# A change to a kernel

A Trainium2 kernel in raw Bass. Each change is traced through the code before it is run; then its result is given, and at the end why.

## The inputs

From the reference program:

~~~python
kernel_name = 'mk_prb_d1_jaxref_r4_a417ac'
_drawn_inputs = setup_inputs
def setup_inputs(seed: int=0):
    np.random.seed(seed)
    _w = jnp.asarray
    def _L0_attn_setup():
        import jax, jax.numpy as jnp
        import numpy as np
        D_MODEL = 256
        N_HEAD = 16
        HEAD_DIM = D_MODEL // N_HEAD
        key = jax.random.key(seed)
        k1, k2, k3 = jax.random.split(key, 3)
        x = jax.random.normal(k1, (2, 512, D_MODEL), dtype=jnp.float32)
        w_in = jax.random.normal(k2, (3 * D_MODEL, D_MODEL), dtype=jnp.float32) * (1.0 / np.sqrt(D_MODEL))
        w_out = jax.random.normal(k3, (D_MODEL, D_MODEL), dtype=jnp.float32) * (1.0 / np.sqrt(D_MODEL))
        return {'x': x, 'w_in': w_in, 'w_out': w_out}
    _L0_attn_in = _L0_attn_setup()
    def _L0_ffn_setup():
        import jax, jax.numpy as jnp
        import numpy as np
        DIM = 256
        def _reference_tuple_inner(x, W_r, W_k, W_v, mu_r, mu_k):
            B, T, C = x.shape
            x_prev = jnp.concatenate([jnp.zeros((B, 1, C), x.dtype), x[:, :-1, :]], axis=1)
            xr = mu_r * x + (1.0 - mu_r) * x_prev
            xk = mu_k * x + (1.0 - mu_k) * x_prev
            r = jax.nn.sigmoid(jnp.einsum('btc,dc->btd', xr, W_r))
            k = jnp.einsum('btc,dc->btd', xk, W_k)
            k_act = jnp.square(jax.nn.relu(k))
            out = r * jnp.einsum('btc,dc->btd', k_act, W_v)
            new_state = x[:, -1, :]
            return (out, new_state)
        key = jax.random.key(seed)
        ks = jax.random.split(key, 6)
        B, T, C = (8, 512, DIM)
        x = jax.random.normal(ks[0], (B, T, C), dtype=jnp.float32)
        s = 1.0 / np.sqrt(C)
        W_r = jax.random.uniform(ks[1], (C, C), jnp.float32, -s, s)
        W_k = jax.random.uniform(ks[2], (C, C), jnp.float32, -s, s)
        W_v = jax.random.uniform(ks[3], (C, C), jnp.float32, -s, s)
        mu_r = jax.random.uniform(ks[4], (C,), jnp.float32)
        mu_k = jax.random.uniform(ks[5], (C,), jnp.float32)
        return {'x': x, 'W_r': W_r, 'W_k': W_k, 'W_v': W_v, 'mu_r': mu_r, 'mu_k': mu_k}
    _L0_ffn_in = _L0_ffn_setup()
    _d = {'L0_attn_x': _L0_attn_in['x'], 'L0_attn_w_in': _L0_attn_in['w_in'], 'L0_attn_w_out': _L0_attn_in['w_out'], 'L0_ffn_W_r': _L0_ffn_in['W_r'], 'L0_ffn_W_k': _L0_ffn_in['W_k'], 'L0_ffn_W_v': _L0_ffn_in['W_v'], 'L0_ffn_mu_r': _L0_ffn_in['mu_r'], 'L0_ffn_mu_k': _L0_ffn_in['mu_k']}
    _x0 = _d['L0_attn_x']
    _d['L0_attn_x'] = jax.random.normal(jax.random.fold_in(jax.random.key(seed), 1), (2, 2048, 256), dtype=_x0.dtype)
    del _x0
    return _d
def setup_inputs(seed=0):
    import zlib
    import numpy as np
    out = dict(_drawn_inputs(seed))
    spreads = {}
    factors = {'L0_ffn_W_r': 3.308, 'L0_ffn_mu_r': 6.652}
    for name, (base, spread) in spreads.items():
        noise = np.random.default_rng([zlib.crc32(name.encode()), seed]).standard_normal(out[name].shape)
        drawn = base * np.exp(spread * noise) if base else spread * noise
        out[name] = jnp.asarray(drawn.astype(out[name].dtype))
    for name, factor in factors.items():
        out[name] = (out[name] * factor).astype(out[name].dtype)
    return out
~~~

## The kernel

This version passes the check below. Parts that the changes do not touch are left out, as marked.

~~~python
from contextlib import ExitStack
import concourse.bass as bass
from concourse import mybir
F32 = mybir.dt.float32
BF16 = mybir.dt.bfloat16
F32R = mybir.dt.float32r
ALU = mybir.AluOpType
ACT = mybir.ActivationFunctionType
AX_X = mybir.AxisListType.X
P = 128
B, T, C = 2, 2048, 256
H, HD = 16, 16
SCALE = 0.25
EPS = 1e-5
CC = C // P
CH = 512
NCH = T // CH
SUB = CH // P
# ... lines 19 to 57 left out
def piece(f):
# ... lines 59 to 61 left out
    return u, j, s, pc, (CH if pc < u else P * (s + 1))
# ... lines 63 to 69 left out
def weighed_columns(u, kt, part):
    q0 = first_query(u, kt)
    if kt == 0 or q0 >= CH // 2:
        return (q0, CH) if part == 1 else None
    return (q0, CH // 2) if part == 0 else (CH // 2, CH)
# ... lines 75 to 101 left out
    at, bank = uses.index((what, which)), bank_of(what, which, G)
# ... lines 103 to 109 left out
def build(nc, x, w_in_t, w_r_t, w_k_t, w_v_t, w_out_t, mu_rk, out):
    parts_d = nc.dram_tensor("parts_d", [2, 2 * B, C, T], F32, kind="Internal").ap()
    vpad_d = nc.dram_tensor("vpad_d", [B * NG, P, NT, GH * HW], F32, kind="Internal").ap()
    ffn_d = nc.dram_tensor("ffn_d", [B * T, C], F32, kind="Internal").ap()
    with ExitStack() as whole:
        ident = whole.enter_context(nc.sbuf_tensor("ident", [P, P], F32))
        w_out_sb = whole.enter_context(nc.sbuf_tensor("w_out_sb", [P, CC, C], F32))
        consts_ready = whole.enter_context(nc.semaphore("consts_ready"))
        ops = Operands(nc, whole, parts_d, vpad_d)
# ... lines 119 to 130 left out
        def sem(name):
            return ctx.enter_context(nc.semaphore(name))
# ... lines 133 to 145 left out
class Operands:
    def __init__(self, nc, ctx, parts_d, vpad_d):
        def sb(name, shape, dt=F32):
            return ctx.enter_context(nc.sbuf_tensor(name, shape, dt))
        def sem(name):
            return ctx.enter_context(nc.semaphore(name))
        self.LOADS = len(Q_PARTS) * 2 * 16
        self.q_op = sb("q_op", [P, 2, GH // 2, T], F32R)
        self.k_op = sb("k_op", [P, 2, GH // 2, T], F32R)
        self.v_sb = sb("v_sb", [P, 2, NT, GH * HW])
        self.after = sb("after", [P, 2, NT, GH, HD])
# ... lines 157 to 178 left out
        self.shift_d = nc.dram_tensor("shift_d", [2, SHIFT_PARTS, 2, GH // 2, CH], F32, kind="Internal").ap()
        self.parts_in = parts_d.rearrange("r (z b) (cc g e j d) t -> r z (b cc) g e d j t", b=B, cc=CC, g=2, e=2, j=GH // 2)
# ... lines 181 to 213 left out
    def load_scores(self, sp, i, p, half):
        cols = slice(half * (T // 2), (half + 1) * (T // 2))
        loaded = (self.front_loaded, self.back_loaded)[half][p]
        for r in range(len(Q_PARTS)):
            for e in range(2):
                rows = slice(e * HALF + r * HD, e * HALF + (r + 1) * HD)
                sp.dma_start(self.q_op[rows, p, :, cols].bitcast(F32),
# ... lines 221 to 223 left out
    def load_chunk(self, sp, c):
        cols = slice(c * CH, (c + 1) * CH)
        for r in range(len(Q_PARTS)):
            for e in range(2):
                rows = slice(e * HALF + r * HD, e * HALF + (r + 1) * HD)
                sp.dma_start(self.q_op[rows, 0, :, cols].bitcast(F32),
# ... lines 230 to 234 left out
    def place_shift(self, sp, p, u, n):
# ... lines 236 to 241 left out
        for part in range(SHIFT_PARTS):
            for e in range(2):
                row = e * HALF + ROWS + part
                sp.dma_start(self.q_op[row:row + 1, p, :, u * CH:(u + 1) * CH].bitcast(F32),
                             self.shift_d[u % 2, part, e].unsqueeze(0)).then_inc(self.shift_loaded[u % 2], 16)
# ... lines 247 to 250 left out
        values = self.v_sb[:, p].rearrange("p t (h w) -> p t h w", w=HW)
        for j in range(NT - 2, -1, -1):
            if j < NT - 2:
                pool.wait_ge(self.after_ready, n * (NT - 1) + NT - 2 - j)
            pool.tensor_tensor(self.after[:, p, j], self.after[:, p, j + 1], values[:, j + 1, :, 0:HD], ALU.add).then_inc(self.after_ready, 1)
    def score_piece(self, pe, ps_m, ring, f, p, base):
        u, j, s, pc, width = piece(f)
        pe.wait_ge(self.piece_reduced, base + f + 1 + MRING - ring)
        q0 = u * CH + s * P
        for e in (1, 0):
            rows = slice(e * HALF, e * HALF + ROWS)
            last = pe.matmul(ps_m[:, f % ring * 2 + e, 0:width], self.q_op[rows, p, j, q0:q0 + P],
                             self.k_op[rows, p, j, pc * CH:pc * CH + width], start=True, stop=(pc < u))
        if pc == u:
            for k in range(2):
                for e in (1, 0):
                    half = slice(e * HALF, (e + 1) * HALF)
                    last = pe.matmul(ps_m[:, f % ring * 2 + e, s * P + k * HALF:width], self.pick16[half, k],
                                     self.mask16[half, k, k * HALF:P], start=False, stop=(k == 1))
        last.then_inc(self.piece_ready, 1)
    def reduce_piece(self, dve, ps_m, ring, f, base):
        u, j, s, pc, width = piece(f)
        dve.wait_ge(self.piece_ready, base + f + 1)
        bank = f % ring * 2
        both = self.part_max[:, u].rearrange("p (e j s) c -> p e j s c", j=GH // 2, s=SUB)[:, :, j, s, pc]
        dve.tensor_reduce(both, ps_m[:, bank:bank + 2, 0:width], AX_X, ALU.max).then_inc(self.piece_reduced, 1)
    def max_step(self, dve, k, u, n, reduced):
        by_head = [self.shift[:, u, :, part].rearrange("p s h -> p h s") for part in range(SHIFT_PARTS)]
        if k == 0:
            dve.wait_ge(self.piece_reduced, reduced + MRING)
            dve.tensor_reduce(self.row_max[:, u].rearrange("p h s -> p (h s)"), self.part_max[:, u, :, 0:u + 2], AX_X,
                              ALU.max).then_inc(self.max_ready, 1)
        if k == 1:
            dve.wait_ge(self.max_ready, n + 1)
            dve.tensor_scalar(by_head[0].bitcast(F32R), self.row_max[:, u], -1.0, None, ALU.mult).then_inc(self.hi_ready, 1)
        if k == 2:
            dve.wait_ge(self.hi_ready, n + 1)
            dve.scalar_tensor_tensor(by_head[1], self.row_max[:, u], -1.0, by_head[0], ALU.mult,
                                     ALU.subtract).then_inc(self.shift_ready, 1)
        if k == 3:
            dve.wait_ge(self.shift_ready, n + 1)
            if n >= 2:
                dve.wait_ge(self.shift_stored, (n - 1) * (P // HW) * 16)
            dve.transpose(self.shift_t[:, u % 2], self.shift[:, u].rearrange("p s r h -> p (s r h)")).then_inc(self.shift_t_ready, 1)
    def after_piece(self, dve, f, n0, base, close):
        for u in range(NCH):
            k = f + 1 - PIECE0[u + 1]
            if k == 0 and close:
                for step in range(MAX_STEPS):
                    self.max_step(dve, step, u, n0 + u, base + PIECE0[u + 1])
            elif 0 <= k < MAX_STEPS and not (u == NCH - 1 or close):
                self.max_step(dve, k, u, n0 + u, base + PIECE0[u + 1])
def stage_tokens(nc, block, x, w_in_t, w_r_t, w_k_t, w_v_t, w_out_t, mu_rk,
                 parts_d, vpad_d, ffn_d, ident, w_out_sb, consts_ready, ops, stores):
    with ExitStack() as ctx:
        def sb(name, shape, dt=F32):
            return ctx.enter_context(nc.sbuf_tensor(name, shape, dt))
        def ps(name, shape):
            return ctx.enter_context(nc.psum_tensor(name, shape, F32))
        def sem(name):
            return ctx.enter_context(nc.semaphore(name))
        w_in_sb = sb("w_in_sb", [P, CC, 3 * C])
        w_r_sb = sb("w_r_sb", [P, CC, C])
        w_k_sb = sb("w_k_sb", [P, CC, C])
        w_v_sb = sb("w_v_sb", [P, CC, C])
        mu = sb("mu", [P, 2, CC])
        one_less_mu = sb("one_less_mu", [P, 2, CC])
        zeros = sb("zeros", [P, CC, 1])
        x_in = sb("x_in", [P, 2, SUB, C])
        stats = sb("stats", [P, SUB, 6])
        mean_var = sb("mean_var", [P, SUB, 2])
        var_eps = sb("var_eps", [P, SUB])
        root = sb("root", [P, SUB])
        inv_root = sb("inv_root", [P, SUB])
        fix = sb("fix", [P, SUB])
        rstd = sb("rstd", [P, SUB])
        xn = sb("xn", [P, SUB, C])
        xn_t = sb("xn_t", [P, CC, CH + 1])
        mixed = sb("mixed", [P, 2, CC, CH])
        parts = sb("parts", [P, 2, 2, 2 * CC, CH])
# ... lines 331 to 336 stand in the diff
        ps_m = ps("ps_pieces", [P, 2, CH])
        w_in_loaded, weights_loaded, mu_loaded = sem("w_in_loaded"), sem("weights_loaded"), sem("mu_loaded")
        x_loaded = [sem("x_loaded0"), sem("x_loaded1")]
        parts_stored, v_stored, ffn_stored, gated_ready = stores.parts_stored, stores.v_stored, stores.ffn_stored, stores.gated_ready
        setup_done, mu_ready = sem("setup_done"), sem("mu_ready")
        stats_ready, aggr_ready, var_ready = sem("stats_ready"), sem("aggr_ready"), sem("var_ready")
        root_ready, newton, rstd_ready = sem("root_ready"), sem("newton"), sem("rstd_ready")
        xn_ready, xt_ready, halo_ready, xn_t_ready = sem("xn_ready"), sem("xt_ready"), sem("halo_ready"), sem("xn_t_ready")
        prev_ready, mixed_ready = sem("prev_ready"), sem("mixed_ready")
        qk_ready, hi_ready, parts_ready = sem("qk_ready"), sem("hi_ready"), sem("parts_ready")
        v_ready, v_pad_ready = sem("v_ready"), sem("v_pad_ready")
# ... lines 348 to 353 stand in the diff
        passed = sem("passed")
        CREDIT, PARTS_STORED, FREE = stores.CREDIT, stores.PARTS, stores.FREE
        @block.sync
        def _(sp):
            def load_chunk(c):
                sp.wait_ge(parts_stored[c % 2], CREDIT + (c // 2 + 1) * PARTS_STORED)
                ops.load_chunk(sp, c)
            def batch(b, last):
                for c in range(NCH):
                    par = c % 2
                    n = b * NCH + c
                    if not (last and c == NCH - 1):
                        sp.wait_ge(ffn_ready, n * 2 + FREE)
                        sp.sem_inc(passed, 1)
                        sp.dma_start(x_in[:, 1 - par], x_tiles[n + 1]).then_inc(x_loaded[1 - par], 16)
                    if c == 1 and not last:
                        ops.place_ones(sp)
                    if c > 0 and not last:
                        load_chunk(c - 1)
                    if last and c == 0:
                        load_chunk(NCH - 1)
                        for i in range(2):
                            sp.wait_ge(v_stored[i], CREDIT + b * (NCH // 2) * SUB * 16)
                        ops.load_values(sp, 0, 0)
                    if n == B * NCH - 1:
                        ops.place_shift(sp, 0, 1, 1)
                    sp.wait_ge(v_pad_ready, (n + 1) * 2)
                    dst = vpad_d.rearrange("(b g) p t f -> b p t g f", b=B)
                    for s in range(SUB):
                        sp.dma_start(dst[b, :, c * SUB + s],
                                     v_pad[:, par, s].rearrange("p (g h) w -> p g (h w)", h=GH)).then_inc(v_stored[par], 16)
                    sp.wait_ge(parts_ready, (n + 1) * 4)
                    for part in range(2):
                        dst = parts_d[part].rearrange("(z b) (cc p) t -> b p z cc t", b=B, p=P)
                        for z in range(2):
                            sp.dma_start(dst[b, :, z, :, c * CH:(c + 1) * CH],
                                         parts[:, par, part, z * CC:(z + 1) * CC]).then_inc(parts_stored[par], 16)
                    if n == B * NCH - 2:
                        ops.place_shift(sp, 0, 0, 0)
                    sp.wait_ge(ffn_ready, n * 2 + 2 + FREE)
                    sp.dma_start(ffn_tiles[n], ffn[:, par]).then_inc(ffn_stored[par], 16)
            sp.dma_start(x_in[:, 0], x_tiles[0]).then_inc(x_loaded[0], 16)
            sp.dma_start(w_in_sb[:], w_in_t.rearrange(by_channel, p=P)).then_inc(w_in_loaded, 16)
            sp.dma_start(mu[:], mu_rk).then_inc(mu_loaded, 16)
            for w, w_sb in ((w_k_t, w_k_sb), (w_r_t, w_r_sb), (w_v_t, w_v_sb), (w_out_t, w_out_sb)):
                sp.dma_start(w_sb[:], w.rearrange(by_channel, p=P)).then_inc(weights_loaded, 16)
            for i in range(2):
                sp.sem_inc(parts_stored[i], CREDIT)
                sp.sem_inc(v_stored[i], CREDIT)
                sp.sem_inc(ffn_stored[i], CREDIT)
            sp.sem_inc(ffn_ready, FREE)
            sp.sem_inc(gate_ready, FREE)
            sp.sem_inc(gated_ready, FREE)
            sp.sem_inc(ops.piece_reduced, MRING)
            for half in range(2):
                sp.sem_inc(ops.shift_loaded[half], ops.SHIFTS)
            for b in range(B):
# ... lines 411 to 416 stand in the diff
                    n = b * NCH + c
                    if last and c == NCH - 1:
# ... lines 419 to 424 stand in the diff
                        pool.tensor_tensor(ffn[:, par, tiles], ffn[:, par, tiles], x_in[:, par, tiles],
                                           ALU.add).then_inc(ffn_ready, 1)
            pool.memset(ident[:], 0.0).then_inc(setup_done, 1)
            pool.memset(zeros[:], 0.0).then_inc(setup_done, 1)
            pool.wait_ge(setup_done, 2)
            pool.affine_select(out=ident[:], in_=ident[:], compare_op=ALU.not_equal, fill=1.0, base=0,
# ... lines 431 to 436 stand in the diff
            dve.wait_ge(x_loaded[par], 16 * loads)
            for s in range(SUB):
                dve.bn_stats(stats[:, s], x_in[:, par, s]).then_inc(stats_ready, 1)
            dve.wait_ge(stats_ready, n * SUB + SUB)
            dve.sem_inc(passed, 1)
            for s in range(SUB):
                dve.bn_aggr(mean_var[:, s], stats[:, s]).then_inc(aggr_ready, 1)
            dve.wait_ge(aggr_ready, n * SUB + SUB)
            dve.tensor_scalar(var_eps[:], mean_var[:, :, 1], EPS, None, ALU.add).then_inc(var_ready, 1)
        def normalise_tokens(dve, n, par):
            dve.wait_ge(root_ready, n + 1)
            dve.reciprocal(inv_root[:], root[:]).then_inc(newton, 1)
            dve.wait_ge(newton, n * 4 + 1)
            dve.tensor_tensor(fix[:], inv_root[:], inv_root[:], ALU.mult).then_inc(newton, 1)
            dve.wait_ge(newton, n * 4 + 2)
            dve.tensor_tensor(fix[:], fix[:], var_eps[:], ALU.mult).then_inc(newton, 1)
            dve.wait_ge(newton, n * 4 + 3)
            dve.tensor_scalar(fix[:], fix[:], -0.5, 1.5, ALU.mult, ALU.add).then_inc(newton, 1)
            dve.wait_ge(newton, n * 4 + 4)
            dve.tensor_tensor(rstd[:], inv_root[:], fix[:], ALU.mult).then_inc(rstd_ready, 1)
            dve.wait_ge(rstd_ready, n + 1)
            for s in range(SUB):
                dve.tensor_scalar(xn[:, s], x_in[:, par, s], mean_var[:, s, 0:1], rstd[:, s:s + 1],
# ... lines 460 to 465 stand in the diff
                                      None, ALU.mult).then_inc(prev_ready, 1)
            def mix_tokens(n, z):
                for cc in range(CC):
                    dve.wait_ge(prev_ready, n * 4 + 2 * (1 - z) + cc + 1)
                    dve.scalar_tensor_tensor(mixed[:, z, cc], xn_t[:, cc, 1:CH + 1], mu[:, z, cc:cc + 1],
                                             mixed[:, z, cc], ALU.mult, ALU.add).then_inc(mixed_ready, 1)
            def low_part(n, par, j):
                dve.wait_ge(hi_ready, n * 4 + j + 1)
                dve.scalar_tensor_tensor(parts[:, par, 1, j], ps_qk[:, j % 2], SCALE if j < CC else 1.0,
                                         parts[:, par, 0, j], ALU.mult, ALU.subtract).then_inc(parts_ready, 1)
            def gate_half(n, par, half):
                dve.wait_ge(o_ready, n * 2 + half + 1)
                dve.wait_ge(gate_ready, FREE + n * 2 + half + 1)
                dve.tensor_tensor(ffn[:, par, half * 2:half * 2 + 2], ffn[:, par, half * 2:half * 2 + 2],
                                  ps_qk[:, half].rearrange("p (s c) -> p s c", c=C), ALU.mult).then_inc(gated_ready, 1)
            def batch(b, last):
                def pieces(c, step):
                    for f in pieces_beside_tokens(b * NCH + c, step):
                        ops.reduce_piece(dve, ps_m, 1, f, 0)
                        ops.after_piece(dve, f, 0, 0, False)
                for c in range(NCH):
                    par = c % 2
                    n = b * NCH + c
                    dve.wait_ge(xn_t_ready, n + 1)
                    prev_terms(1)
                    pieces(c, 0)
                    low_part(n, par, 0)
                    prev_terms(0)
                    pieces(c, 1)
                    low_part(n, par, 1)
                    mix_tokens(n, 1)
                    pieces(c, 2)
                    pieces(c, 3)
                    if not (last and c == NCH - 1):
                        token_stats(dve, n + 1, 1 - par, b * 2 + (c + 1) // 2 + 1)
                    low_part(n, par, 2)
                    pieces(c, 4)
                    mix_tokens(n, 0)
                    low_part(n, par, 3)
                    pieces(c, 5)
                    pieces(c, 6)
                    if not (last and c == NCH - 1):
                        normalise_tokens(dve, n + 1, 1 - par)
                    pieces(c, 7)
                    pieces(c, 8)
                    pieces(c, 9)
                    pieces(c, 10)
                    gate_half(n, par, 0)
                    pieces(c, 11)
                    gate_half(n, par, 1)
            token_stats(dve, 0, 0, 1)
            normalise_tokens(dve, 0, 0)
# ... lines 518 to 523 stand in the diff
        def _(act):
# ... lines 525 to 532 stand in the diff
            def high_part(n, par, j):
                act.wait_ge(qk_ready, n * 4 + j + 1)
                act.activation(parts[:, par, 0, j].bitcast(F32R), ps_qk[:, j % 2], ACT.Copy,
                               scale=SCALE if j < CC else 1.0).then_inc(hi_ready, 1)
            def keep_v(n, par, half):
                act.wait_ge(v_ready, n * 2 + half + 1)
                act.copy(v_pad[:, par, 2 * half:2 * half + 2, :, 0:HD],
                         ps_vr[:, half].rearrange("p s (h d) -> p s h d", d=HD)).then_inc(v_pad_ready, 1)
            def batch(b, last):
                for c in range(NCH):
                    par = c % 2
                    n = b * NCH + c
                    stores = b * 2 + c // 2
                    act.wait_ge(parts_stored[par], stores * PARTS_STORED + CREDIT)
                    high_part(n, par, 0)
                    high_part(n, par, 1)
                    act.wait_ge(v_stored[par], stores * (SUB * 16) + CREDIT)
                    keep_v(n, par, 0)
                    keep_v(n, par, 1)
                    high_part(n, par, 2)
                    high_part(n, par, 3)
                    if not (last and c == NCH - 1):
                        take_root(n + 1)
                    act.wait_ge(kt_ready, n + 1)
                    act.activation(k_act[:], ps_xt[:], ACT.Relu).then_inc(relu_ready, 1)
                    act.wait_ge(ffn_stored[par], stores * 16 + CREDIT)
                    for half in range(2):
                        act.wait_ge(r_ready, n * 2 + half + 1)
                        act.activation(ffn[:, par, half * 2:half * 2 + 2], ps_vr[:, half], ACT.Sigmoid).then_inc(gate_ready, 1)
# ... lines 562 to 567 stand in the diff
                batch(b, b == B - 1)
        @block.tensor
        def _(pe):
            def turn_tokens(n):
                pe.wait_ge(xn_ready, n * SUB + SUB)
                if not isinstance(n, int) or n > 0:
                    pe.wait_ge(relu_ready, n)
                for cc in range(CC):
                    for s in range(SUB):
                        last = pe.transpose(ps_xt[:, cc, s * P:(s + 1) * P], xn[:, s, cc * P:(cc + 1) * P], ident[:])
                last.then_inc(xt_ready, 1)
            def project_qk(n, j):
                if j >= 2:
# ... lines 581 to 589 stand in the diff
                    for cc in range(CC):
                        t = half * 2 + s
                        last = pe.matmul(psum[:, s], lhs[:, cc, t * P:(t + 1) * P], weights[:, cc],
                                         start=(cc == 0), stop=(cc == CC - 1))
                return last
            def batch(b, last_batch):
                def pieces(c, step):
                    at = (b * NCH + c, step)
                    some = pieces_beside_tokens(*at)
                    for f in some:
                        if f == 0:
                            pe.wait_ge(ops.consts_made, 10)
                        if f in PIECE0:
                            pe.wait_ge(ops.chunk_loaded[PIECE0.index(f)], 2 * ops.LOADS)
# ... lines 604 to 615 stand in the diff
                        project_qk(n, j)
                        pieces(c, 2 + j)
                    pe.wait_ge(weights_loaded, 16 * 4)
                    pe.wait_ge(mixed_ready, n * 4 + 2)
                    for m in range(CC):
                        for cc in range(CC):
                            last = pe.matmul(ps_xt[:, m], w_k_sb[:, cc, m * P:(m + 1) * P], mixed[:, 1, cc],
                                             start=(cc == 0), stop=(cc == CC - 1))
                        if m == CC - 1:
                            last.then_inc(kt_ready, 1)
                        pieces(c, 6 + m)
                    pe.wait_ge(mixed_ready, n * 4 + 4)
                    for half in range(2):
                        pe.wait_ge(v_pad_ready, n * 2 + half + 1)
                        two_tiles(ps_vr[:, half], half, mixed[:, 0], w_r_sb).then_inc(r_ready, 1)
                        pieces(c, 8 + half)
                    if not (last_batch and c == NCH - 1):
                        turn_tokens(n + 1)
                    pe.wait_ge(k_act_ready, n + 1)
                    for half in range(2):
                        pe.wait_ge(parts_ready, n * 4 + 3 + half)
                        two_tiles(ps_qk[:, half].rearrange("p (s c) -> p s c", c=C), half, k_act,
                                  w_v_sb).then_inc(o_ready, 1)
                        pieces(c, 10 + half)
            pe.wait_ge(consts_ready, 1)
            turn_tokens(0)
            pe.wait_ge(w_in_loaded, 16)
            for b in range(B):
                batch(b, b == B - 1)
def stage_attention(nc, block, ops, stores, ident, attn_t, ffn_d, w_out_sb, out):
    with ExitStack() as ctx:
        def sb(name, shape, dt=F32):
            return ctx.enter_context(nc.sbuf_tensor(name, shape, dt))
        def ps(name, shape):
            return ctx.enter_context(nc.psum_tensor(name, shape, F32))
        def sem(name):
            return ctx.enter_context(nc.semaphore(name))
        probs = sb("probs", [P, PRING, CH])
        masked_weight = sb("masked_weight", [P, NCH, GH * SUB])
        v_masked = sb("v_masked", [P, 2, SUB, GH * HW])
        sums = sb("sums", [P, 2, CH])
        turned = sb("turned", [P, CH])
        inv_denom = sb("inv_denom", [P, CH // HW])
        normed = sb("normed", [P, 2, CH])
        ps_s = ps("ps_s", [P, SRING, CH])
        ps_m = ps("ps_m", [P, MBANKS, CH])
        ps_o = ps("ps_o", [P, CH])
        weight_ready, diag_ready = sem("weight_ready"), sem("diag_ready")
        suffix_ready, v_after_ready = sem("suffix_ready"), sem("v_after_ready")
        scores_ready, probs_ready, probs_masked, probs_used = (
            sem("scores_ready"), sem("probs_ready"), sem("probs_masked"), sem("probs_used"))
        masked_done, sums_ready, turned_ready, denom_ready, divided, normed_ready = (
            sem("masked_done"), sem("sums_ready"), sem("turned_ready"), sem("denom_ready"),
            sem("divided"), sem("normed_ready"))
        normed_stored = [sem("normed_stored0"), sem("normed_stored1")]
        ffn_loaded = [sem(f"ffn_loaded{k}") for k in range(ORING)]
        out_stored = [sem(f"out_stored{k}") for k in range(ORING)]
        y_ready, total_ready = sem("y_ready"), sem("total_ready")
        ffn_tiles = ffn_d.rearrange("(n s p) c -> n p s c", s=SUB, p=P)
        out_tiles = out.rearrange("(n s p) c -> n p s c", s=SUB, p=P)
        passed = sem("passed_mask")
        STORES = GH * 16
        USED = PRING // GH
        q_op, k_op, v_sb, after, v_after = ops.q_op, ops.k_op, ops.v_sb, ops.after, ops.v_after
        keys_after, ones, row_max, shift_loaded, SHIFTS = ops.keys_after, ops.ones, ops.row_max, ops.shift_loaded, ops.SHIFTS
        front_loaded, back_loaded, after_ready, max_ready, shift_ready = (
            ops.front_loaded, ops.back_loaded, ops.after_ready, ops.max_ready, ops.shift_ready)
        total = [buf[:, 0, half * 8:half * 8 + 8].rearrange("p (s a) f -> p s (a f)", s=SUB)
                 for buf in (v_sb, v_after) for half in range(ORING // 2)]
        def score_bank(bank):
            return ps_s[:, bank] if bank < SRING else ps_m[:, MBANKS - WIDER + bank - SRING]
        def unit_of(i, p, u):
            return (i * 2 + p) * NCH + u
        def weighed_to(n):
            return n // NCH * KTILES + KT0[n % NCH] + USED
        @block.sync
        def _(sp):
            def keep_normed(i, p, u):
                sp.wait_ge(normed_ready, unit_of(i, p, u) + 3)
                for h in range(GH):
                    row = (p * GH + h) * HD
                    sp.dma_start(attn_t[row:row + HD, i, u * CH:(u + 1) * CH],
# ... lines 698 to 747 left out
        def _(pool):
            def weigh_after(p, u, n):
# ... lines 750 to 755 left out
                pool.tensor_tensor(v_masked[:, u % 2].rearrange("p s (h w) -> p s h w", w=HW), by_head, weight,
                                   ALU.mult).then_inc(diag_ready, 1)
# ... lines 758 to 796 left out
        def _(act):
# ... lines 798 to 810 left out
            def group(i, p, first=False, last=False):
                G = i * 2 + p
                for u in range(NCH):
                    nxt = NCH if u == NCH - 1 else 0
                    for kt in range(key_tiles(u)):
                        width = CH - first_query(u, kt)
# ... lines 817 to 841 left out
        def _(dve):
            def norm_step(k, n, par, stored):
# ... lines 844 to 853 left out
                if k == 2:
                    dve.wait_ge(denom_ready, n + 1)
                    dve.tensor_tensor(blocks[:, :, 0:HD], blocks[:, :, 0:HD],
                                      inv_denom[:].unsqueeze(2).broadcast_to([P, CH // HW, HD]), ALU.mult).then_inc(divided, 1)
# ... lines 858 to 861 left out
            def add_tile(k):
# ... lines 863 to 865 left out
                dve.tensor_tensor(total[n % ORING][:, t], total[n % ORING][:, t], ps_m[:, k % (MBANKS - WIDER), 0:C],
# ... lines 867 to 894 left out
        def _(pe):
# ... lines 896 to 916 left out
            def score_tile(u, kt, at, i, p, first, last):
# ... lines 918 to 922 left out
                pe.matmul(score_bank(bank_of("scores", slot, i * 2 + p))[:, 0:CH - q0], k_op[rows, p, h % 2, kt * P:(kt + 1) * P],
                          q_op[rows, p, h % 2, u * CH + q0:(u + 1) * CH], start=True, stop=True).then_inc(scores_ready, 1)
            def weigh_values(p, u, kt, G, part):
                n = G * NCH + u
                if weighed_columns(u, kt, part) is None:
# ... lines 928 to 935 left out
                q1, q2 = weighed_columns(u, kt, part)
                for at, h in enumerate(HEAD_AT):
# ... lines 938 to 940 left out
                if part == 1:
# ... lines 942 to 947 left out
            def finish_unit(p, u, G, step, part):
                weigh_values(p, u, key_tiles(u) - LAG + step, G, part)
            def output_tile(k):
# ... lines 951 to 957 left out
                for cc in range(CC):
                    last = pe.matmul(ps_m[:, k % (MBANKS - WIDER), 0:C], attn_t[:, b * CC + cc, c * CH + t * P:c * CH + (t + 1) * P],
                                     w_out_sb[:, cc], start=(cc == 0), stop=(cc == CC - 1))
# ... lines 961 to 973 left out
            def group(i, p, first=False, last=False):
# ... lines 975 to 978 left out
                for u in range(NCH):
                    nxt = NCH if u == NCH - 1 else 0
                    pe.wait_ge(shift_loaded[u % 2], (G * (NCH // 2) + u // 2 + 2) * SHIFTS)
                    for kt in range(key_tiles(u)):
                        at = m = 0
                        for op in order_at(u, kt, last):
# ... lines 985 to 999 left out
                            if op in "AB":
                                part = "AB".index(op)
                                if kt >= LAG:
                                    weigh_values(p, u, kt - LAG, G, part)
                                elif u > 0:
                                    finish_unit(p, u - 1, G, kt, part)
                                elif not first:
                                    finish_unit(1 - p, NCH - 1, G - 1, kt, part)
                if last:
                    masked_keys(p, NCH - 1, G)
                    for step in range(LAG):
                        for part in range(2):
                            finish_unit(p, NCH - 1, G, step, part)
# ... lines 1013 to 1024 left out
def kernel(L0_attn_x, L0_attn_w_in, L0_attn_w_out, L0_ffn_W_r, L0_ffn_W_k, L0_ffn_W_v, L0_ffn_mu_r, L0_ffn_mu_k):
# ... lines 1026 to 1031 left out
    inputs = {
        "x": laid(L0_attn_x).reshape(B * T, C),
# ... lines 1034 to 1043 left out
    y = nc.dram_tensor("y", (B * T, C), F32, kind="ExternalOutput").ap()
    build(nc, *args, y)
    r = run_bass_kernel_spmd(nc, [inputs], core_ids=[0])
    return r.results[0]["y"].reshape(B, T, C)
~~~

## The check

Each version is built for the chip and then run in the instruction-level simulator with its race detector on. The run must end, and the outputs must be finite and agree with the reference within bounds. A version can fail by a data race, a semaphore race, a deadlock, NaN or inf, wrong values, a read of memory that it has not written, or a refusal by the build. The simulator fills memory that was never written with NaN and refuses most reads of bytes that still belong to an earlier tile. The race detector takes semaphore waits and drains, with what follows from them, as order. Queue order serves between TensorE's matmuls and transposes, except in the row-tile case below; on another engine it does not order a compute instruction's write after an earlier compute instruction's read, whatever the distance. It also counts as data races, when nothing orders them, two engines on one PSUM bank and 32-partition quadrant, reads included; two matmuls from different row tiles of one tiling mode into one bank and quadrant; and two Pool instructions in which different Q7 cores both read or both write the same 16 partitions, the cores being counted from each operand's start partition. A wait on an engine's compute instruction covers its earlier compute instructions. Most reads of SBUF or PSUM bytes last written under another tensor's name are refused, padding included.

## Change 1, to the kernel above

~~~diff
--- before.py
+++ after.py
@@ -331,6 +331,8 @@
         v_pad = sb("v_pad", [P, 2, SUB, H, HW])
         k_act = sb("k_act", [P, CC, CH])
         ffn = sb("ffn", [P, 2, SUB, C])
+        split = ops.q_op[:, 1].rearrange("p j (part cc n) -> p j part cc n", part=2, cc=CC)
+        x_split, w_split = split[:, 0], split[:, 1]
         ps_xt = ps("ps_xt", [P, CC, CH])
         ps_qk = ps("ps_qk", [P, 2, CH])
         ps_vr = ps("ps_vr", [P, 2, 2, C])
@@ -348,6 +350,8 @@
         r_ready, gate_ready = sem("r_ready"), sem("gate_ready")
         kt_ready, relu_ready, k_act_ready = sem("kt_ready"), sem("relu_ready"), sem("k_act_ready")
         o_ready, ffn_ready = sem("o_ready"), sem("ffn_ready")
+        x_hi_ready, x_lo_ready = sem("x_hi_ready"), sem("x_lo_ready")
+        w_hi_ready, w_lo_ready = sem("w_hi_ready"), sem("w_lo_ready")
         x_tiles = x.rearrange("(n s p) c -> n p s c", s=SUB, p=P)
         ffn_tiles = ffn_d.rearrange("(n s p) c -> n p s c", s=SUB, p=P)
         by_channel = "(cc p) n -> p cc n"
@@ -411,6 +415,10 @@
                 batch(b, b == B - 1)
         @block.gpsimd
         def _(pool):
+            def low_tokens(n):
+                pool.wait_ge(x_hi_ready, n + 1)
+                pool.wait_ge(xn_t_ready, n + 1)
+                pool.tensor_tensor(x_split[:, 1], xn_t[:, :, 1:CH + 1], x_split[:, 0].bitcast(F32), ALU.subtract).then_inc(x_lo_ready, 1)
             def batch(b, last):
                 for c in range(NCH):
                     par = c % 2
@@ -419,6 +427,8 @@
                         ops.add_up_after(pool, 0, 0, 1)
                     pool.wait_ge(relu_ready, n + 1)
                     pool.tensor_tensor(k_act[:], k_act[:], k_act[:], ALU.mult).then_inc(k_act_ready, 1)
+                    if not (last and c == NCH - 1):
+                        low_tokens(n + 1)
                     for half in range(2):
                         tiles = slice(half * 2, half * 2 + 2)
                         pool.wait_ge(gated_ready, FREE + n * 2 + half + 1)
@@ -431,6 +441,7 @@
                                pattern=[[-1, P]], channel_multiplier=1).then_inc(consts_ready, 1)
             pool.memset(v_pad[:, :, :, :, HD:HW], 1.0).then_inc(setup_done, 1)
             ops.set_constants(pool)
+            low_tokens(0)
             for b in range(B):
                 batch(b, b == B - 1)
         def token_stats(dve, n, par, loads):
@@ -460,6 +471,10 @@
                                   ALU.subtract, ALU.mult).then_inc(xn_ready, 1)
         @block.vector
         def _(dve):
+            def low_weights():
+                dve.wait_ge(w_hi_ready, 1)
+                dve.scalar_tensor_tensor(w_split[:, 1], w_in_sb[:, :, 0:2 * C], 1.0, w_split[:, 0].bitcast(F32),
+                                         ALU.mult, ALU.subtract).then_inc(w_lo_ready, 1)
             def prev_terms(z):
                 for cc in range(CC):
                     dve.tensor_scalar(mixed[:, z, cc], xn_t[:, cc, 0:CH], one_less_mu[:, z, cc:cc + 1],
@@ -518,6 +533,7 @@
             dve.wait_ge(mu_loaded, 16)
             dve.tensor_scalar(one_less_mu[:], mu[:], -1.0, 1.0, ALU.mult, ALU.add).then_inc(mu_ready, 1)
             dve.wait_ge(mu_ready, 1)
+            low_weights()
             for b in range(B):
                 batch(b, b == B - 1)
         @block.scalar
@@ -525,8 +541,12 @@
             def take_root(n):
                 act.wait_ge(var_ready, n + 1)
                 act.activation(root[:], var_eps[:], ACT.Sqrt).then_inc(root_ready, 1)
+            def high_weights():
+                act.wait_ge(w_in_loaded, 16)
+                act.activation(w_split[:, 0], w_in_sb[:, :, 0:2 * C], ACT.Copy).then_inc(w_hi_ready, 1)
             def keep_tokens(n, first):
                 act.wait_ge(xt_ready, n + 1)
+                act.activation(x_split[:, 0], ps_xt[:], ACT.Copy).then_inc(x_hi_ready, 1)
                 act.copy(xn_t[:, :, 0:1], zeros[:] if first else xn_t[:, :, CH:CH + 1]).then_inc(halo_ready, 1)
                 act.wait_ge(halo_ready, n + 1)
                 act.copy(xn_t[:, :, 1:CH + 1], ps_xt[:]).then_inc(xn_t_ready, 1)
@@ -562,6 +582,7 @@
                     if not (last and c == NCH - 1):
                         keep_tokens(n + 1, c == NCH - 1)
             take_root(0)
+            high_weights()
             act.wait_ge(setup_done, 3)
             keep_tokens(0, True)
             for b in range(B):
@@ -581,9 +602,14 @@
                     pe.wait_ge(parts_ready, n * 4 + j - 1)
                 else:
                     pe.wait_ge(gated_ready, n * 2 + j + 1)
-                for cc in range(CC):
-                    last = pe.matmul(ps_qk[:, j % 2], w_in_sb[:, cc, j * P:(j + 1) * P],
-                                     xn_t[:, cc, 1:CH + 1], start=(cc == 0), stop=(cc == CC - 1))
+                products = [(w, x, cc) for w, x in ((0, 0), (1, 0), (0, 1)) for cc in range(CC)]
+                for k, (w, x, cc) in enumerate(products):
+                    if (w, j) == (1, 0):
+                        pe.wait_ge(w_lo_ready, 1)
+                    if (x, j) == (1, 0):
+                        pe.wait_ge(x_lo_ready, n + 1)
+                    last = pe.matmul(ps_qk[:, j % 2], w_split[:, w, cc, j * P:(j + 1) * P], x_split[:, x, cc],
+                                     start=(k == 0), stop=(k == len(products) - 1))
                 last.then_inc(qk_ready, 1)
             def two_tiles(psum, half, lhs, weights):
                 for s in range(2):
@@ -604,12 +630,13 @@
                         ops.score_piece(pe, ps_m, 1, f, 0, 0)
                 for c in range(NCH):
                     n = b * NCH + c
-                    pe.wait_ge(xn_t_ready, n + 1)
+                    pe.wait_ge(x_hi_ready, n + 1)
                     for j in range(2):
                         project_qk(n, j)
                         pieces(c, j)
                     for half in range(2):
                         pe.wait_ge(gate_ready, n * 2 + half + 1)
+                        pe.wait_ge(xn_t_ready, n + 1)
                         two_tiles(ps_vr[:, half], half, xn_t[:, :, 1:CH + 1], w_in_sb[:, :, 2 * C:3 * C]).then_inc(v_ready, 1)
                         pieces(c, 2 + half)
                     for j in range(2, 4):
~~~

### Trace

1. Hunks in order.
 - Views: `split` over `ops.q_op[:, 1]`, then `x_split` and `w_split`.
 - Four semaphores: `x_hi_ready`, `x_lo_ready`, `w_hi_ready`, `w_lo_ready`.
 - Pool: `low_tokens(n)`, reading `xn_t` and `x_split[:, 0]`, writing `x_split[:, 1]`; called for 0 after `set_constants`, and for n+1 after the `k_act` square.
 - Vector: `low_weights`, writing `w_split[:, 1]`, once before the batches.
 - Scalar: `high_weights`, writing `w_split[:, 0]`, and a Copy of `ps_xt` into `x_split[:, 0]` at the head of `keep_tokens`.
 - Tensor: `project_qk` now makes six F32R matmuls into `ps_qk[:, j % 2]`; the wait at the chunk head becomes `x_hi_ready`, and `xn_t_ready` moves before the v product.

2. Shapes. In `parts_in`, C = 256 = cc 2 · g 2 · e 2 · j · 16, so j = GH // 2 = 2. `q_op[:, 1]` is [128, 2, 2048]. With part=2 and cc=2, n is 512. `split[:, 0]` is [128, 2, 2, 512] (x) and `split[:, 1]` the same (w). `x_split[:, 0]` is [128, 2, 512], equal to `ps_xt` [P, CC, CH] and to `xn_t[:, :, 1:CH + 1]`. `w_split[:, 0]` is [128, 2, 512], equal to `w_in_sb[:, :, 0:2 * C]`. For j = 3 the stationary slice is 384:512, inside. x and w are disjoint in j. No SBUF is added.

3. Operand legality. The Copy reads two PSUM banks into SBUF, as `act.copy(xn_t..., ps_xt[:])` does. Pool has SBUF operands only, all starting at partition 0, so each Q7 core keeps its own 16 partitions. The Vector inputs `w_in_sb` and `w_split` both start in quadrant 0. Each matmul has F32R on both sides, 128 stationary columns, 512 moving columns and one fp32 bank of output. The tiles are written as F32R and the high ones read back through `.bitcast(F32)`, the same width.

4. Who else touches `q_op[:, 1]` in this stage? The stage's `load_chunk` writes `q_op[rows, 0, ...]`. Its `place_shift` calls are `(sp, 0, 1, 1)` and `(sp, 0, 0, 0)`, both p = 0. Score pieces call `score_piece(..., f, 0, 0)`, reading p = 0. The bodies of `place_ones` and `set_constants` are left out, so whether either touches `q_op[:, 1]` cannot be read; the printed writes of q rows from ROWS on are the shifts.

5. First reads of the weights. `high_weights` waits `w_in_loaded` 16 and increments `w_hi_ready`. `low_weights` waits `w_hi_ready` 1; its own read of `w_in_sb` follows the DMA through that chain. Does PE ever wait for `w_hi_ready`? No, yet its first product reads `w_split[:, 0]`. It first waits `x_hi_ready` ≥ 1, whose increment is on the Copy in `keep_tokens(0)`, issued on Scalar after `high_weights`. A wait on an engine's compute instruction covers its earlier compute instructions, so the high weights are there. The first (1, 0) product waits `w_lo_ready` 1. Nothing printed in this stage rewrites the weights.

6. n = 0 tokens. PE `turn_tokens(0)` makes `xt_ready` 1. Scalar copies the high part (`x_hi_ready` 1), then the halo, then `xn_t` (`xn_t_ready` 1). Pool waits both at 1 and makes `x_lo_ready` 1. PE at j = 0 does the four products without the low tokens, then waits `x_lo_ready` 1. At j = 1 to 3 there is no wait, but j = 0 already passed it on the same queue, and chunk 1's low part is not yet allowed (step 7).

7. Overwrites, middle trip n = 3 to 4.
 - Scalar writes `x_split[:, 0]` in `keep_tokens(4)` after `xt_ready` 5. That increment is on a transpose issued after all of PE's `project_qk(3, j)`, so PE's reads are covered.
 - Pool's read of the high part and of `xn_t` in `low_tokens(3)` must precede the same writes. PE waited `x_lo_ready` 4 in `project_qk(3, 0)`, before `turn_tokens(4)`. Covered through PE.
 - Pool writes `x_split[:, 1]` in `low_tokens(4)` after `x_hi_ready` 5, which follows `xt_ready` 5, hence after PE's chunk 3 reads.
 - The new Pool reader of `xn_t` waits `xn_t_ready` 5, so it reads the new chunk.

8. The moved wait. Does PE lose an order for `ps_xt`? Scalar reads `ps_xt` twice. PE's next write there is the k product, after `pe.wait_ge(xn_t_ready, n + 1)` in the v loop, and that increment is on the second reader. The k product also waits `mixed_ready`. Before the v loop PE writes only `ps_qk`, guarded by `gated_ready`, and `ps_m`, with its own waits. The v product reads `xn_t` after its wait. No PSUM bank gains two simultaneous users.

9. Deadlock at start. Scalar: `take_root(0)` needs `var_ready` from Vector; `high_weights` needs only a DMA; then `setup_done` 3, met by Pool before `set_constants`. Vector reaches `low_weights` after normalising chunk 0, which needs `root_ready`, issued before `high_weights`. PE's `turn_tokens(0)` needs `xn_ready` and `ident`. Pool's `low_tokens(0)` needs Scalar only. No cycle in the printed lines.

10. Deadlock inside the loop. Pool now stops at `low_tokens(n + 1)` before its ffn additions of chunk n. What does `x_hi_ready` n + 2 need? Scalar's sigmoids of chunk n, then `xt_ready` n + 2, from PE's `turn_tokens(n + 1)`. PE issues that before waiting `k_act_ready`, and Pool has already issued the square. PE needs `xn_ready` from `normalise_tokens(n + 1)`, before Vector's `gate_half(n)`. That needs x of chunk n + 1, loaded after `ffn_ready` n·2 + FREE, which is chunk n − 1's additions, already done by Pool. Scalar's `ffn_stored` wait concerns chunk n − 2. So no link returns to chunk n's additions. With n = 6 the call is `low_tokens(7)`; at n = 7 the guard skips it, matching `keep_tokens` and `turn_tokens`. `add_up_after` at n = 7 comes after chunk 7's low part was made, so PE does not depend on it for `x_lo_ready`.

11. Semaphores. Each new one is raised by one engine, one step at a time: x ones to 8, w ones to 1. No wait can be met by different increments.

12. Values. Products are hi·hi, lo_w·hi_x and hi_w·lo_x; only lo·lo is dropped. `start=(k == 0)` and `stop` at k = 5 make one group per bank, and no other group opens in that bank between them. `ps_qk` still holds the full sum, which `high_part` and `low_part` split as before.

13. Hand-over to attention. The next writer of `q_op[:, 1]` is the p = 1 load there, in left-out lines. If it is on sync, the queue has already passed `sp.wait_ge(ffn_ready, n * 2 + 2 + FREE)` for n = 7; that follows `gated_ready`, `o_ready` and thus PE's last projection. The tensor name stays `q_op`. Rows the DMAs do not rewrite lie past the rows that the printed score pieces read.

14. Weighing. No fault follows from the printed lines. The riskiest new access is Scalar's overwrite of `x_split[:, 0]` while Pool may still read it; `pe.wait_ge(x_lo_ready, n + 1)` before the next transposes closes it. What remains is the unseen `place_ones` and `set_constants`, and the builder's view of a Pool output in F32R, on which the Trainium skill does not say. The forecast is a pass.

Verdict before the run: it passes the check (chance of passing: 84 in 100).

### Result

The version passed the check.

## Why change 1 passed

A near version failed with a data race:

~~~text
PsumBankConflict: PSUM bank conflict (core 0): Activation READ(ps_xt) and the earlier DVE READ(ps_xt) both use PSUM bank 0, partitions 0-31, and nothing orders them: the earlier instruction is DVE instruction #21 and engine Activation is only synchronized with DVE instructions through #18.
[cut]
~~~

From that version to this one (the hunks that bear on the fault; 2 others are left out):

~~~diff
--- before.py
+++ after.py
@@ -416,4 +416,8 @@
         @block.gpsimd
         def _(pool):
+            def low_tokens(n):
+                pool.wait_ge(x_hi_ready, n + 1)
+                pool.wait_ge(xn_t_ready, n + 1)
+                pool.tensor_tensor(x_split[:, 1], xn_t[:, :, 1:CH + 1], x_split[:, 0].bitcast(F32), ALU.subtract).then_inc(x_lo_ready, 1)
             def batch(b, last):
                 for c in range(NCH):
@@ -424,4 +428,6 @@
                     pool.wait_ge(relu_ready, n + 1)
                     pool.tensor_tensor(k_act[:], k_act[:], k_act[:], ALU.mult).then_inc(k_act_ready, 1)
+                    if not (last and c == NCH - 1):
+                        low_tokens(n + 1)
                     for half in range(2):
                         tiles = slice(half * 2, half * 2 + 2)
@@ -436,4 +442,5 @@
             pool.memset(v_pad[:, :, :, :, HD:HW], 1.0).then_inc(setup_done, 1)
             ops.set_constants(pool)
+            low_tokens(0)
             for b in range(B):
                 batch(b, b == B - 1)
@@ -469,8 +476,4 @@
                 dve.scalar_tensor_tensor(w_split[:, 1], w_in_sb[:, :, 0:2 * C], 1.0, w_split[:, 0].bitcast(F32),
                                          ALU.mult, ALU.subtract).then_inc(w_lo_ready, 1)
-            def low_tokens(n):
-                dve.wait_ge(x_hi_ready, n + 1)
-                dve.scalar_tensor_tensor(x_split[:, 1], ps_xt[:], 1.0, x_split[:, 0].bitcast(F32),
-                                         ALU.mult, ALU.subtract).then_inc(x_lo_ready, 1)
             def prev_terms(z):
                 for cc in range(CC):
@@ -522,6 +525,4 @@
                     pieces(c, 8)
                     pieces(c, 9)
-                    if not (last and c == NCH - 1):
-                        low_tokens(n + 1)
                     pieces(c, 10)
                     gate_half(n, par, 0)
@@ -534,5 +535,4 @@
             dve.wait_ge(mu_ready, 1)
             low_weights()
-            low_tokens(0)
             for b in range(B):
                 batch(b, b == B - 1)
~~~

The easiest place to break is `ps_xt`, both banks of which Scalar reads twice in `keep_tokens`: once into `x_split[:, 0]`, then again with `act.copy(xn_t[:, :, 1:CH + 1], ps_xt[:])`. Between the two stands only a wait on Scalar's own `halo_ready`.

In the near version Vector formed the low part from `ps_xt[:]` after `dve.wait_ge(x_hi_ready, n + 1)`. That wait is met by Scalar's first read, so Vector's read and Scalar's second read are unordered. The message names this kind of pair: an Activation read and an earlier DVE read of bank 0. Counting Vector's compute instructions gives 18 up to the last `xn` write, then `one_less_mu`, `low_weights` and `low_tokens(0)` as #21. So the pair is likely `low_tokens(0)` against the copy into `xn_t`. Scalar knows Vector only through #18, by way of `xn_ready` and `xt_ready`.

The rule comes from the check and the PSUM page: two engines on one bank and quadrant collide, reads included.

Here Pool subtracts from `xn_t[:, :, 1:CH + 1]` in SBUF, after `pool.wait_ge(xn_t_ready, n + 1)`. Scalar is then the only reader of `ps_xt` at that point. PE's `pe.wait_ge(x_lo_ready, n + 1)` before the next transposes keeps the new SBUF reads ahead of the overwrite.

The trace in hindsight. The forecast was right. Step 8 decided it, with step 3: Pool's operands are all in SBUF, and "No PSUM bank gains two simultaneous users". The recount holds: `x_lo_ready` reaches 8, and PE waits for 4 at n = 3 before `turn_tokens(4)`. Step 14 ranked the overwrite of `x_split[:, 0]` as riskiest; the near run shows that a second engine reading `ps_xt` was the closer danger, and step 8 covers it only briefly. Steps 4 and 13 rested on left-out lines: `place_ones`, `set_constants` and the p = 1 loads. The pass settles for the checker that these do no harm, and that the build takes Pool's output into the `q_op` view. Chip behaviour was not run.

To carry over. When a change adds a reader of a PSUM tile, check it against every other engine's accesses to that bank, reads included, and see that its wait covers the other engine's last access and not merely its first, or that any access it does not cover is itself ordered behind the new reader.
